# First attention layer: instruction order of the pipelined step on ScalarE, TensorE and VectorE, with the relative-index computation moved one item ahead

A Trainium2 kernel in raw Bass, reviewed for correctness before it was run.

## The reference

~~~python
import numpy as np
import jax
import jax.numpy as jnp
def _softmax(x, axis=-1):
    return jax.nn.softmax(x, axis=axis)
def _gelu(x):
    return jax.nn.gelu(x, approximate=True)
def _silu(x):
    return jax.nn.silu(x)
def _sigmoid(x):
    return jax.nn.sigmoid(x)
def _layernorm(x, axis=-1, eps=1e-05):
    m = jnp.mean(x, axis=axis, keepdims=True)
    v = jnp.var(x, axis=axis, keepdims=True)
    return (x - m) / jnp.sqrt(v + eps)
def _scatter_add(tgt, idx, src, axis=0):
    return tgt.at[idx].add(src)
def _segment_sum(src, seg, n):
    return jax.ops.segment_sum(src, seg, n)
kernel_name = 'mk_gnn_resnorm_d2_gnn_r8_c98f08'
def setup_inputs(seed: int=0):
    np.random.seed(seed)
    _w = jnp.asarray
    def _rec_inputs():
        import jax
        import jax.numpy as jnp
        _gk = jax.random.key(seed)
        x = -0.0003713 + 1 * jax.random.normal(jax.random.fold_in(_gk, 1), (6250, 128), jnp.float32)
        _s = jax.random.randint(jax.random.fold_in(_gk, 2), (100000,), 0, 6250, jnp.int32)
        _d = jax.random.randint(jax.random.fold_in(_gk, 3), (100000,), 0, 6250, jnp.int32)
        _loop = jnp.arange(6250, dtype=jnp.int32)
        src = jnp.concatenate([_s, _d, _loop])
        dst = jnp.concatenate([_d, _s, _loop])
        _o = jnp.argsort(dst, stable=True)
        src = src[_o]
        dst = dst[_o]
        edge_attr_32 = 0.000135552 + 1.00015 * jax.random.normal(jax.random.fold_in(_gk, 12), (206250, 32), jnp.float32)
        edge_attr_32_n2 = 0.000135552 + 1.00015 * jax.random.normal(jax.random.fold_in(_gk, 13), (206250, 32), jnp.float32)
        return (x, src, dst, edge_attr_32, edge_attr_32_n2)
    x, src, dst, edge_attr_32, edge_attr_32_n2 = _rec_inputs()
    def _L0_gnn_setup():
        import jax, jax.numpy as jnp
        import numpy as np
        N_NODES = 12500
        N_EDGES = 200000
        D = 128
        NEG_SLOPE = 0.2
        key = jax.random.key(seed)
        k1, k2, k3, k4, k5, k6 = jax.random.split(key, 6)
        x = jax.random.normal(k1, (N_NODES, D), dtype=jnp.float32)
        src = jax.random.randint(k2, (N_EDGES,), 0, N_NODES)
        dst = jax.random.randint(k3, (N_EDGES,), 0, N_NODES)
        W = jax.random.uniform(k4, (D, D), dtype=jnp.float32, minval=-1.0, maxval=1.0) / np.sqrt(D)
        a_left = jax.random.uniform(k5, (1, D), dtype=jnp.float32, minval=-1.0, maxval=1.0) / np.sqrt(D)
        a_right = jax.random.uniform(k6, (1, D), dtype=jnp.float32, minval=-1.0, maxval=1.0) / np.sqrt(D)
        return {'x': x, 'src': src, 'dst': dst, 'W': W, 'a_left': a_left, 'a_right': a_right}
    _L0_gnn_all = _L0_gnn_setup()
    _L0_gnn_in = {k: v for k, v in _L0_gnn_all.items() if k in ('W', 'a_left', 'a_right')}
    del _L0_gnn_all
    def _L1_gnn_setup():
        import jax, jax.numpy as jnp
        import numpy as np
        N_NODES = 12500
        N_EDGES = 200000
        NODE_DIM = 128
        EDGE_DIM = 32
        OUT_DIM = 128
        key = jax.random.key(seed)
        ks = jax.random.split(key, 8)
        x = jax.random.normal(ks[0], (N_NODES, NODE_DIM), dtype=jnp.float32)
        edge_index = jax.random.randint(ks[1], (2, N_EDGES), 0, N_NODES, dtype=jnp.int64)
        edge_attr = jax.random.normal(ks[2], (N_EDGES, EDGE_DIM), dtype=jnp.float32)
        edge_t = jax.random.normal(ks[3], (N_EDGES, EDGE_DIM), dtype=jnp.float32)
        in_m = NODE_DIM + 2 * EDGE_DIM
        Wm = jax.random.uniform(ks[4], (in_m, OUT_DIM), minval=-1.0, maxval=1.0) / np.sqrt(in_m)
        bm = jax.random.uniform(ks[5], (OUT_DIM,), minval=-1.0, maxval=1.0) / np.sqrt(in_m)
        Wr = jax.random.uniform(ks[6], (NODE_DIM, OUT_DIM), minval=-1.0, maxval=1.0) / np.sqrt(NODE_DIM)
        br = jax.random.uniform(ks[7], (OUT_DIM,), minval=-1.0, maxval=1.0) / np.sqrt(NODE_DIM)
        return {'x': x, 'edge_index': edge_index, 'edge_attr': edge_attr, 'edge_t': edge_t, 'Wm': Wm, 'bm': bm, 'Wr': Wr, 'br': br}
    _L1_gnn_all = _L1_gnn_setup()
    _L1_gnn_in = {k: v for k, v in _L1_gnn_all.items() if k in ('Wm', 'bm', 'Wr', 'br')}
    del _L1_gnn_all
    return {'x': x, 'src': src, 'dst': dst, 'edge_attr_32': edge_attr_32, 'edge_attr_32_n2': edge_attr_32_n2, 'L0_gnn_W': _L0_gnn_in['W'], 'L0_gnn_a_left': _L0_gnn_in['a_left'], 'L0_gnn_a_right': _L0_gnn_in['a_right'], 'L1_gnn_Wm': _L1_gnn_in['Wm'], 'L1_gnn_bm': _L1_gnn_in['bm'], 'L1_gnn_Wr': _L1_gnn_in['Wr'], 'L1_gnn_br': _L1_gnn_in['br']}
def reference(x, src, dst, edge_attr_32, edge_attr_32_n2, L0_gnn_W, L0_gnn_a_left, L0_gnn_a_right, L1_gnn_Wm, L1_gnn_bm, L1_gnn_Wr, L1_gnn_br):
    import jax
    import jax.numpy as jnp
    def _L0_gnn_ref(x, src, dst, W, a_left, a_right):
        import jax, jax.numpy as jnp
        import numpy as np
        N_NODES = 12500
        N_EDGES = 200000
        D = 128
        NEG_SLOPE = 0.2
        n = x.shape[0]
        h = x @ W.T
        e_l = h @ a_left.T
        e_r = h @ a_right.T
        e = e_l[src] + e_r[dst]
        e = jnp.where(e >= 0, e, NEG_SLOPE * e)
        e = e[:, 0]
        m = jax.ops.segment_max(e, dst, num_segments=n)
        m = jnp.where(jnp.isfinite(m), m, 0.0)
        ex = jnp.exp(e - m[dst])
        denom = jax.ops.segment_sum(ex, dst, num_segments=n)
        alpha = ex / jnp.maximum(denom[dst], 1e-38)
        msg = h[src] * alpha[:, None]
        out = jax.ops.segment_sum(msg, dst, num_segments=n)
        return out
    def _L1_gnn_ref(x, edge_index, edge_attr, edge_t, Wm, bm, Wr, br):
        import jax, jax.numpy as jnp
        import numpy as np
        N_NODES = 12500
        N_EDGES = 200000
        NODE_DIM = 128
        EDGE_DIM = 32
        OUT_DIM = 128
        row, col = (edge_index[0], edge_index[1])
        msg = jnp.concatenate([x[col], edge_attr, edge_t], axis=1)
        agg = jax.ops.segment_sum(msg, row, num_segments=x.shape[0])
        out = agg @ Wm + bm
        out = 0.5 * out + (x @ Wr + br)
        return out
    edge_index = jnp.stack([src, dst])
    x = _layernorm(x + _L0_gnn_ref(x, src, dst, L0_gnn_W, L0_gnn_a_left, L0_gnn_a_right), axis=-1)
    x = _layernorm(x + _L1_gnn_ref(x, edge_index, edge_attr_32, edge_attr_32_n2, L1_gnn_Wm, L1_gnn_bm, L1_gnn_Wr, L1_gnn_br), axis=-1)
    return x
_drawn_inputs = setup_inputs
def setup_inputs(seed=0):
    import zlib
    import numpy as np
    out = dict(_drawn_inputs(seed))
    spreads = {}
    factors = {'L0_gnn_a_right': 5.495, 'L1_gnn_bm': 4.885}
    for name, (base, spread) in spreads.items():
        noise = np.random.default_rng([zlib.crc32(name.encode()), seed]).standard_normal(out[name].shape)
        drawn = base * np.exp(spread * noise) if base else spread * noise
        out[name] = jnp.asarray(drawn.astype(out[name].dtype))
    for name, factor in factors.items():
        out[name] = (out[name] * factor).astype(out[name].dtype)
    return out
~~~

## The kernel before

This version passed the check below.

Parts that the change does not touch are left out, as marked.

~~~python
import concourse.bass as bass
from concourse import mybir
from contextlib import ExitStack
N = 6250
D = 128
E = 206250
FE = 64
P = 128
NB = (N + P - 1) // P
NBP = NB + 1
NP = NBP * P
PAD_NODE = NB * P
CH = 4
IT = CH * P
IT_BITS = IT.bit_length() - 1
EC = -(-(E + IT) // (P * 16)) * 16
EP = EC * P
SLOTS = 6
DEPTH = 3
K = -(-(E // IT + NB - DEPTH) // SLOTS) * SLOTS + DEPTH
KC = K + 2 * SLOTS
TW = D + 3
SW = D + 2
RW = D + 1
PARTS = 3
LAST = N - (NB - 1) * P
HG = 3
SKIP = float(1 << 22)
SLOPE = 0.2
EPS = 1e-5
LEAST = -1e30
MOST = 1e38
DST, SRC = 0, 1
assert K >= E // IT + NB and EP - IT >= E and K % SLOTS == DEPTH and KC <= 512 and IT == 1 << IT_BITS
f32, bf16, i32 = mybir.dt.float32, mybir.dt.bfloat16, mybir.dt.int32
ALU, ACT, AX = mybir.AluOpType, mybir.ActivationFunctionType, mybir.AxisListType
class Shared:
    pass
def at_least(eng, s, n):
    if not isinstance(n, int) or n > 0:
        eng.wait_ge(s, n)
def after(i, c, each):
    return i * each + each * (c // SLOTS + 1)
LOOPS = (K - DEPTH) // SLOTS
def skewed(eng, step, beside=None):
    for c in range(DEPTH):
        step(0, c)
# ... lines 48 to 59 left out
def ahead(eng, work):
# ... lines 61 to 65 left out
    for c in range(SLOTS, SLOTS + DEPTH):
        work(LOOPS - 1, c)
def item(i, c):
    return not isinstance(i, int) or 0 <= i * SLOTS + c < K
def setup_stage(nc, g, xn, xt, w, wt, a2, wm, wr, bm, br, src_h, dst_h):
    with ExitStack() as ctx:
        def sb(name, shape, dt=f32):
            return ctx.enter_context(nc.sbuf_tensor(name, shape, dt))
        def sem(name):
            return ctx.enter_context(nc.semaphore(name))
        HW = D + 2
# ... lines 77 to 101 left out
        ps = [ctx.enter_context(nc.psum_tensor(f"ps_s{i}", [P, 512], f32)) for i in range(8)]
# ... lines 103 to 128 left out
        def _(pool):
# ... lines 130 to 144 left out
            pool.memset(g.acc[:, :, :], 0.0).then_inc(s_const, 1)
            pool.memset(g.erm[:, :, 1:2], LEAST).then_inc(s_const, 1)
            pool.wait_ge(s_id, 3)
            pool.tensor_copy(g.identb[:, :], g.ident[:, :]).then_inc(s_const, 1)
            pool.wait_ge(s_const, 1)
            pool.tensor_copy(g.iotab[:, :], g.iota[:, 0:P]).then_inc(s_const, 1)
        @block.scalar
        def _(act):
            act.wait_ge(s_wx, 1)
            nc.scalar.activation(wx[:, D:HW], ps[7][:, 0:2], ACT.Copy).then_inc(s_wxc, 1)
            for i in range(groups):
                nb = min(HG, NBP - HG * i)
                act.wait_ge(s_h, i + 1)
                nc.scalar.activation(g.table[:, HG * i:HG * i + nb, 0:HW],
                                     ps[i % 4][:, 0:nb * HW].rearrange("p (b w) -> p b w", w=HW), ACT.Copy).then_inc(s_hc, 1)
        @block.tensor
        def _(pe):
            pe.wait_ge(s_ld, 160)
            nc.tensor.matmul(ps[7][:, 0:2], w_sb[:, :], a_sb[:, :], start=True, stop=True).then_inc(s_wx, 1)
            pe.wait_ge(s_wxc, 1)
            for i in range(groups):
# ... lines 166 to 171 left out
            pe.wait_ge(s_const, 2)
            nc.tensor.matmul(ps[6][0:1, 0:P], low[:, 0:1], g.ident[:, :], start=True, stop=True).then_inc(s_lowt, 1)
            pe.wait_ge(s_lowm, 1)
            nc.tensor.matmul(ps[6][:, P:P + 1], g.ones[0:1, :], low[0:1, 1:2], start=True, stop=True).then_inc(s_lowb, 1)
            pe.wait_ge(s_cnt, 1)
            nc.tensor.matmul(ps[4][:, 0:2 * NBP], g.ones[:, :], cnt[:, :, :].rearrange("p a b -> p (a b)"), start=True, stop=True)
            nc.tensor.matmul(ps[5][:, 0:NBP], tri[:, :], cnt[:, SRC, :], start=True, stop=True).then_inc(s_tot, 1)
            for a in range(2):
                pe.wait_ge(s_col, 1)
                at_least(pe, s_itc, a)
                nc.tensor.matmul(ps[0][:, 0:KC], c128[0:NB, :], past[0:NB, a, :], start=True, stop=True)
                nc.tensor.matmul(ps[1][0:1, 0:KC], col[0:NB, 2 * a + 1:2 * a + 2], past[0:NB, a, :], start=True, stop=True).then_inc(s_it, 1)
        @block.vector
        def _(dve):
# ... lines 186 to 212 left out
            with dve.Fori(0, NB) as b:
                for a, hi in enumerate((hi_dst, g.hi)):
                    dve.wait_ge(s_chain, b * 2 + chain[0] + a - 1)
                    nc.vector.tensor_scalar(here[:, a, :], hi[:, :], g.iota[:, bass.ds(b, 1)], 0.0, ALU.is_equal, ALU.add,
                                            accum_out=cnt[:, a, bass.ds(b, 1)]).then_inc(s_chain, 1)
            chain[0] += 2 * NB
            dve.wait_ge(s_chain, chain[0])
# ... lines 220 to 222 left out
            link(nc.vector.tensor_scalar(toti[:, :, :], tot[:, :, :], float(IT - 1), None, ALU.add))
            link(nc.vector.tensor_scalar(toti[:, :, :], toti[:, :, :], IT_BITS, None, ALU.arith_shift_right))
            link(nc.vector.tensor_copy(nit[:, :, :], toti[:, :, :]))
            for a in range(2):
                link(nc.vector.tensor_tensor_scan(itend[:, a, :], g.ones[:, 0:NBP], nit[:, a, :], 0.0, ALU.mult, ALU.add))
            link(nc.vector.tensor_tensor_scan(run[:, SRC, :], g.ones[:, 0:NBP], tot[:, SRC, :], 0.0, ALU.mult, ALU.add))
            link(nc.vector.tensor_tensor(before[:, :], run[:, SRC, :], tot[:, SRC, :], ALU.subtract))
            link(nc.vector.tensor_tensor(g.off[:, 0:NBP], before[:, :], ps[5][:, 0:NBP], ALU.add))
            link(nc.vector.scalar_tensor_tensor(dlt[:, :, :], nit[:, :, :], -float(IT), tot[:, :, :], ALU.mult, ALU.add))
            for a in range(2):
                for i, t in enumerate((itend, dlt)):
                    link(nc.vector.scalar_tensor_tensor(junk[:, :], t[:, a, :], 1.0, g.ident[:, 0:NBP], ALU.mult, ALU.mult,
                                                        accum_out=col[:, 2 * a + i:2 * a + i + 1]))
                link(nc.vector.tensor_scalar(past[:, a, :], g.iota[:, 0:KC], col[:, 2 * a:2 * a + 1], None, ALU.is_ge))
            nc.vector.tensor_copy(low[:, 3:4], col[:, 0:1]).then_inc(s_col, 1)
            for a, cap in ((DST, EP - IT), (SRC, E)):
                dve.wait_ge(s_it, a + 1)
                link(nc.vector.tensor_copy(g.b128[:, a, :], ps[0][:, 0:KC]))
                link(nc.vector.tensor_scalar(g.bt[:, a, :], g.b128[0:1, a, :], 1.0 / P, None, ALU.mult))
                link(nc.vector.scalar_tensor_tensor(e0f[:, a, :], g.iota[0:1, 0:KC], float(IT), ps[1][0:1, 0:KC], ALU.mult, ALU.add))
                nc.vector.tensor_scalar(g.e0t[:, a, :], e0f[:, a, :], float(cap), None, ALU.min).then_inc(s_itc, 1)
def first_layer_stage(nc, g, meta_h):
    with ExitStack() as ctx:
        def sb(name, shape, dt=f32):
            return ctx.enter_context(nc.sbuf_tensor(name, shape, dt))
        def sem(name):
            return ctx.enter_context(nc.semaphore(name))
        def bank(name, dt=f32):
            return ctx.enter_context(nc.psum_tensor(name, [P, CH * P], dt))
        meta = sb("meta1", [P, SLOTS, CH, 2], i32)
        rows = sb("rows", [P, SLOTS, CH, TW])
        rel = sb("rel1", [P, 2, CH])
        hot = sb("hot1", [P, DEPTH, CH, P], bf16)
        hot_t = sb("hot_t1", [P, 2, CH * P])
        seen = sb("seen", [P, 2, CH * P], bf16)
        wgt = sb("wgt", [P, 2, CH, P])
        mx = sb("mx", [P, 2, 5])
        sc = sb("sc", [P, 2, 4, CH])
        fade = sb("fade", [P, DEPTH, 1])
        here = sb("here1", [P, EC], bf16)
        scan = sb("scan", [P, EC])
        posi = sb("posi", [P, EC], i32)
        ps_t = [bank(f"ps_t{i}", bf16) for i in range(2)]
        ps_x = [bank(f"ps_x{i}") for i in range(2)]
        ps_o = [bank(f"ps_o{i}") for i in range(2)]
        ps_e = [bank(f"ps_e{i}") for i in range(2)]
        meta_in = [sem(f"meta_in{i}") for i in range(SLOTS)]
        gathered = [sem(f"gathered{i}") for i in range(SLOTS)]
        (s_rel, s_hot, s_turned, s_hot_t, s_spread, s_max, s_sum, s_leaky, s_m, s_grown, s_kept, s_picked, s_z, s_lz,
         s_q, s_p, s_wgt, s_out, s_fade, s_acc, s_pass, s_here, s_scan, s_pos, s_posi, s_stored) = (
            sem(f"l1_{n}") for n in ("rel", "hot", "turned", "hot_t", "spread", "max", "sum", "leaky", "m",
                                     "grown", "kept", "picked", "z", "lz", "q", "p", "wgt", "out", "fade", "acc", "pass",
                                     "here", "scan", "pos", "posi", "stored"))
        block = ctx.enter_context(nc.Block())
        @block.sync
        def _(sp):
            def load(i, c):
                s, k = c % SLOTS, i * SLOTS + c
                e0 = sp.value_load(g.e0t[0:1, DST, bass.ds(k, 1)], min_val=0, max_val=EP - IT)
                at_least(sp, s_rel, k - SLOTS + 1)
                at_least(sp, s_out, k - SLOTS + 1)
                sp.dma_start(meta[:, s, :, :], meta_h[bass.ds(e0, IT), :].rearrange("(p j) w -> p j w", p=P)).then_inc(meta_in[s], 16)
            ahead(sp, load)
            sp.wait_ge(s_posi, 1)
            sp.dma_start(g.pos_d.rearrange("(p c) -> p c", p=P), posi[:, :]).then_inc(s_stored, 16)
            sp.wait_ge(s_stored, 16)
        @block.gpsimd
        def _(pool):
            def gather(i, c):
                s, k = c % SLOTS, i * SLOTS + c
                pool.wait_ge(meta_in[s], after(i, c, 16))
                at_least(pool, s_out, k - SLOTS + 1)
                pool.sem_inc(s_pass, 1)
                for j in range(CH):
                    pool.indirect_dma_start(out=rows[:, s, j, :], out_offset=None, in_=g.table_d,
                                            in_offset=bass.IndirectOffsetOnAxis(ap=meta[:, s, j, 0:1], axis=0)).then_inc(gathered[s], 16)
            ahead(pool, gather)
        @block.scalar
        def _(act):
            def step(i, c):
                k = i * SLOTS + c
                if item(i, c - 2):
                    act.wait_ge(s_q, k - 1)
                    at_least(act, s_wgt, k - 3)
                    nc.scalar.activation(sc[:, c % 2, 3, :], sc[:, c % 2, 2, :], ACT.Exp).then_inc(s_p, 1)
                if item(i, c - 1):
                    act.wait_ge(s_grown, k)
                    at_least(act, s_acc, k - 3)
                    nc.scalar.activation(fade[:, (c - 1) % DEPTH, :], mx[:, (c - 1) % 2, 4:5], ACT.Exp).then_inc(s_fade, 1)
                if item(i, c):
                    act.wait_ge(s_turned, k + 1)
                    at_least(act, s_picked, k - 1)
                    at_least(act, s_max, k - 1)
                    nc.scalar.activation(hot_t[:, c % 2, :], ps_t[c % 2][:, :], ACT.Copy).then_inc(s_hot_t, 1)
            skewed(act, step)
        @block.tensor
        def _(pe):
            def step(i, c):
                k = i * SLOTS + c
                u, v = c % 2, (c - 1) % 2
                b = pe.value_load(g.bt[0:1, DST, bass.ds(k - 1, 1)], min_val=0, max_val=NB) if item(i, c - 1) else None
                if item(i, c):
                    pe.wait_ge(gathered[c % SLOTS], after(i, c, 16 * CH))
                    at_least(pe, s_max, k - 1)
                    for j in range(CH):
                        parts = rows[:, c % SLOTS, j, SW:TW].bitcast(bf16)
                        for h in range(2):
                            mm = nc.tensor.matmul(ps_x[u][:, j * P:(j + 1) * P], parts[:, h:h + 1].to_broadcast([P, P]), g.identb[:, :],
                                                  start=h == 0, stop=h == 1)
                    mm.then_inc(s_spread, 1)
                if b is not None:
                    pe.wait_ge(s_kept, k)
                    pe.wait_ge(s_hot_t, k)
                    at_least(pe, s_q, k - 2)
                    for j in range(CH):
                        mm = nc.tensor.matmul(ps_e[v][:, 2 * j:2 * j + 2], hot_t[:, v, j * P:(j + 1) * P], g.erm[:, bass.ds(b, 1), :], start=True, stop=True)
                    mm.then_inc(s_picked, 1)
                if item(i, c):
                    pe.wait_ge(s_hot, k + 1)
                    at_least(pe, s_hot_t, k - 1)
                    for j in range(CH):
                        mm = nc.tensor.transpose(ps_t[u][:, j * P:(j + 1) * P], hot[:, c % DEPTH, j, :], g.identb[:, :])
                    mm.then_inc(s_turned, 1)
                if item(i, c - 2):
                    pe.wait_ge(s_wgt, k - 1)
                    at_least(pe, s_acc, k - 3)
                    for j in range(CH):
                        mm = nc.tensor.matmul(ps_o[u][:, 0:SW], wgt[:, u, j, :], rows[:, (c - 2) % SLOTS, j, 0:SW], start=j == 0, stop=j == CH - 1)
                    mm.then_inc(s_out, 1)
            skewed(pe, step)
        @block.vector
        def _(dve):
            def block_of(i, c):
                if not item(i, c):
                    return None
                return bass.ds(dve.value_load(g.bt[0:1, DST, bass.ds(i * SLOTS + c, 1)], min_val=0, max_val=NB), 1)
            def place(b):
                at_least(dve, s_pos, b)
                nc.vector.tensor_scalar(here[:, :], g.hi[:, :], g.iota[:, bass.ds(b, 1)], None, ALU.is_equal).then_inc(s_here, 1)
                dve.wait_ge(s_here, b + 1)
                nc.vector.tensor_tensor_scan(scan[:, :], g.onesb[:, :], here[:, :], g.off[:, bass.ds(b, 1)], ALU.mult, ALU.add).then_inc(s_scan, 1)
                dve.wait_ge(s_scan, b + 1)
                dve.sem_inc(s_pass, 1)
                nc.vector.copy_predicated(g.pos[:, :], here[:, :].bitcast(mybir.dt.uint16), scan[:, :]).then_inc(s_pos, 1)
            def step(i, c):
                k = i * SLOTS + c
                u, v = c % 2, (c - 1) % 2
                s2 = (c - 2) % SLOTS
                b1, b3 = block_of(i, c - 1), block_of(i, c - 3)
                one, two = item(i, c - 1), item(i, c - 2)
                er_m = ps_e[u][:, 0:2 * CH].rearrange("p (j w) -> p j w", w=2)
                if two:
                    dve.wait_ge(s_picked, k - 1)
                    nc.vector.tensor_tensor(sc[:, u, 0, :], rows[:, s2, :, D], er_m[:, :, 0], ALU.add).then_inc(s_z, 1)
                if one:
                    dve.wait_ge(s_spread, k)
                    dve.wait_ge(s_hot_t, k)
                    at_least(dve, s_max, k - 2)
                    dve.sem_inc(s_pass, 1)
                    nc.vector.tensor_tensor_reduce(seen[:, v, :], ps_x[v][:, :], hot_t[:, v, :], 1.0, 0.0, ALU.mult, ALU.max,
                                                   mx[:, v, 0:1]).then_inc(s_max, 1)
                if two:
                    dve.wait_ge(s_z, k - 1)
                    nc.vector.scalar_tensor_tensor(sc[:, u, 1, :], sc[:, u, 0, :], SLOPE, sc[:, u, 0, :], ALU.mult, ALU.max).then_inc(s_lz, 1)
                if one:
                    dve.wait_ge(s_max, k)
                    nc.vector.tensor_tensor(mx[:, v, 1:2], mx[:, v, 0:1], g.ermin[:, b1, 0], ALU.add).then_inc(s_sum, 1)
                if two:
                    dve.wait_ge(s_lz, k - 1)
                    at_least(dve, s_p, k - 3)
                    nc.vector.tensor_tensor(sc[:, u, 2, :], sc[:, u, 1, :], er_m[:, :, 1], ALU.subtract).then_inc(s_q, 1)
                if one:
                    dve.wait_ge(s_sum, k)
                    nc.vector.scalar_tensor_tensor(mx[:, v, 2:3], mx[:, v, 1:2], SLOPE, mx[:, v, 1:2], ALU.mult, ALU.max).then_inc(s_leaky, 1)
                if item(i, c):
                    dve.wait_ge(meta_in[c % SLOTS], after(i, c, 16))
                    at_least(dve, s_hot, k - 1)
                    nc.vector.tensor_scalar(rel[:, u, :], meta[:, c % SLOTS, :, 1], g.b128[:, DST, bass.ds(k, 1)], None, ALU.subtract).then_inc(s_rel, 1)
                if one:
                    dve.wait_ge(s_leaky, k)
                    at_least(dve, s_kept, k - 1)
                    nc.vector.tensor_tensor(mx[:, v, 3:4], mx[:, v, 2:3], g.erm[:, b1, 1], ALU.max).then_inc(s_m, 1)
                if item(i, c):
                    dve.wait_ge(s_rel, k + 1)
                    at_least(dve, s_wgt, k - 2)
                    at_least(dve, s_turned, k - 2)
                    for j in range(CH):
                        hot_j = nc.vector.tensor_scalar(hot[:, c % DEPTH, j, :], g.iotab[:, :], rel[:, u, j:j + 1], None, ALU.is_equal)
                    hot_j.then_inc(s_hot, 1)
                if one:
                    dve.wait_ge(s_m, k)
                    at_least(dve, s_fade, k - 2)
                    nc.vector.tensor_tensor(mx[:, v, 4:5], g.erm[:, b1, 1], mx[:, v, 3:4], ALU.subtract).then_inc(s_grown, 1)
                if b3 is not None:
                    dve.wait_ge(s_out, k - 2)
                    dve.wait_ge(s_fade, k - 2)
                    at_least(dve, s_acc, k - 3)
                    nc.vector.scalar_tensor_tensor(g.acc[:, b3, :], g.acc[:, b3, :], fade[:, c % DEPTH, :],
                                                   ps_o[v][:, 0:SW].unsqueeze(1), ALU.mult, ALU.add).then_inc(s_acc, 1)
                if one:
                    dve.wait_ge(s_grown, k)
                    at_least(dve, s_picked, k - 1)
                    nc.vector.tensor_tensor(g.erm[:, b1, 1], g.erm[:, b1, 1], mx[:, v, 3:4], ALU.max).then_inc(s_kept, 1)
                if two:
                    dve.wait_ge(s_p, k - 1)
                    at_least(dve, s_out, k - 3)
                    nc.vector.scalar_tensor_tensor(wgt[:, u, :, :], sc[:, u, 3, :].unsqueeze(2).to_broadcast([P, CH, P]), MOST,
                                                   hot[:, (c - 2) % DEPTH, :, :], ALU.min, ALU.mult).then_inc(s_wgt, 1)
            skewed(dve, step, beside=place)
            dve.wait_ge(s_pos, NB)
            nc.vector.tensor_scalar(posi[:, :], g.pos[:, :], -1.0, None, ALU.add).then_inc(s_posi, 1)
def norm_stage(nc, g, val, name, first):
    with ExitStack() as ctx:
        tmp = ctx.enter_context(nc.sbuf_tensor(f"{name}_tmp", [P, NB, D], f32))
        st = ctx.enter_context(nc.sbuf_tensor(f"{name}_st", [P, 5, NB], f32))
        s_sq, s_root, s_v, s_var, s_centred = (
            ctx.enter_context(nc.semaphore(f"{name}_{n}")) for n in ("sq", "root", "v", "var", "centred"))
        block = ctx.enter_context(nc.Block())
        @block.scalar
        def _(act):
            act.wait_ge(s_centred, 1)
            nc.scalar.activation(tmp[:, :, :], val[:, 0:NB, :], ACT.Square).then_inc(s_sq, 1)
            act.wait_ge(s_var, 1)
            nc.scalar.activation(st[:, 3, :], st[:, 2, :], ACT.Sqrt).then_inc(s_root, 1)
        @block.vector
        def _(dve):
            chain = [0]
            def link(ins):
                chain[0] += 1
                ins.then_inc(s_v, 1)
                dve.wait_ge(s_v, chain[0])
            def spread(i):
                return st[:, i, :].unsqueeze(2).to_broadcast([P, NB, D])
            v = val[:, 0:NB, :]
            if first:
                link(nc.vector.tensor_scalar(st[:, 0, :], g.acc[:, 0:NB, SW - 1], 1e-38, None, ALU.max))
                link(nc.vector.reciprocal(st[:, 1, :], st[:, 0, :]))
                link(nc.vector.tensor_tensor(tmp[:, :, :], g.acc[:, 0:NB, 0:D], spread(1), ALU.mult))
                link(nc.vector.tensor_tensor(v, v, tmp[:, :, :], ALU.add))
            link(nc.vector.tensor_reduce(st[:, 0, :], v, axis=AX.X, op=ALU.add))
            link(nc.vector.tensor_scalar(st[:, 1, :], st[:, 0, :], 1.0 / D, None, ALU.mult))
            nc.vector.tensor_tensor(v, v, spread(1), ALU.subtract).then_inc(s_centred, 1)
            dve.wait_ge(s_sq, 1)
            link(nc.vector.tensor_reduce(st[:, 0, :], tmp[:, :, :], axis=AX.X, op=ALU.add))
            nc.vector.tensor_scalar(st[:, 2, :], st[:, 0, :], 1.0 / D, EPS, ALU.mult, ALU.add).then_inc(s_var, 1)
            dve.wait_ge(s_root, 1)
            link(nc.vector.reciprocal(st[:, 4, :], st[:, 3, :]))
            nc.vector.tensor_tensor(v, v, spread(4), ALU.mult)
def project_stage(nc, g):
    with ExitStack() as ctx:
        def sem(name):
            return ctx.enter_context(nc.semaphore(name))
        turned = ctx.enter_context(nc.sbuf_tensor("turned", [P, 2, P], f32))
        rest = ctx.enter_context(nc.sbuf_tensor("rest", [P, 2, P], f32))
        ps_t = [ctx.enter_context(nc.psum_tensor(f"ps_f{i}", [P, 512], f32)) for i in range(2)]
        ps_y = [ctx.enter_context(nc.psum_tensor(f"ps_y{i}", [P, 512], f32)) for i in range(2)]
        ps_r = [ctx.enter_context(nc.psum_tensor(f"ps_r{i}", [P, 512], f32)) for i in range(2)]
        s_half, s_bias, s_turned, s_cp, s_y, s_a, s_b, s_r, s_c, s_sum = (
            sem(f"pj_{n}") for n in ("halved", "bias", "turned", "copied", "y", "part_a", "part_b", "rest", "part_c", "sum"))
        block = ctx.enter_context(nc.Block())
        @block.scalar
        def _(act):
            nc.scalar.activation(g.wmr[:, 0:D], g.wmr[:, 0:D], ACT.Copy, scale=0.5).then_inc(s_half, 1)
            nc.scalar.activation(g.wm2[:, :], g.wm2[:, :], ACT.Copy, scale=0.5).then_inc(s_half, 1)
            for b in range(NB + 1):
                u, v = b % 2, (b - 1) % 2
                if b < NB:
                    act.wait_ge(s_turned, b + 1)
                    at_least(act, s_y, b - 1)
                    nc.scalar.activation(turned[:, u, :], ps_t[u][:, 0:P], ACT.Copy).then_inc(s_cp, 1)
                if b > 0:
                    act.wait_ge(s_y, b)
                    nc.scalar.activation(g.parts[:, b - 1, 0, :], ps_y[v][:, 0:D], ACT.Copy).then_inc(s_a, 1)
                    act.wait_ge(s_r, b)
                    nc.scalar.activation(g.parts[:, b - 1, 1, :], rest[:, v, :], ACT.Copy).then_inc(s_b, 1)
        @block.tensor
        def _(pe):
            pe.wait_ge(s_half, 2)
            pe.wait_ge(s_bias, 1)
            for b in range(NB + 1):
                u, v = b % 2, (b - 1) % 2
                if b < NB:
                    at_least(pe, s_cp, b - 1)
                    nc.tensor.transpose(ps_t[u][:, 0:P], g.x[:, b, :], g.ident[:, :]).then_inc(s_turned, 1)
                if b > 0:
                    pe.wait_ge(s_cp, b)
# ... lines 509 to 511 left out
                    nc.tensor.matmul(ps_r[v][:, 0:D], turned[:, v, :], g.wmr[:, D:2 * D], start=True, stop=False)
                    nc.tensor.matmul(ps_r[v][:, 0:D], g.ones[0:1, :], g.brow[:, 2, :], start=False, stop=True).then_inc(s_y, 1)
        @block.vector
        def _(dve):
            nc.vector.scalar_tensor_tensor(g.brow[:, 2, :], g.brow[:, 0, :], 0.5, g.brow[:, 1, :], ALU.mult, ALU.add).then_inc(s_bias, 1)
            for b in range(NB):
                u = b % 2
                dve.wait_ge(s_y, b + 1)
                nc.vector.tensor_tensor(g.sums[:, b, :], g.x[:, b, :], ps_r[u][:, 0:D], ALU.add).then_inc(s_sum, 1)
                dve.wait_ge(s_a, b + 1)
                at_least(dve, s_c, b - 1)
                nc.vector.tensor_tensor(rest[:, u, :], ps_y[u][:, 0:D], g.parts[:, b, 0, :], ALU.subtract).then_inc(s_r, 1)
                dve.wait_ge(s_b, b + 1)
                nc.vector.tensor_tensor(g.parts[:, b, 2, :], rest[:, u, :], g.parts[:, b, 1, :], ALU.subtract).then_inc(s_c, 1)
            nc.vector.memset(g.parts[:, NB, :, :], 0.0)
            nc.vector.memset(g.sums[:, NB, :], 0.0)
def record_stage(nc, g, meta_h, feat_h):
    with ExitStack() as ctx:
        def sb(name, shape, dt=f32):
            return ctx.enter_context(nc.sbuf_tensor(name, shape, dt))
        def sem(name):
            return ctx.enter_context(nc.semaphore(name))
# ... lines 534 to 542 left out
        ps_t = [ctx.enter_context(nc.psum_tensor(f"ps_h{i}", [P, 512], bf16)) for i in range(2)]
        ps_g = [ctx.enter_context(nc.psum_tensor(f"ps_g{i}", [P, 512], f32)) for i in range(2)]
# ... lines 545 to 550 left out
        def _(sp):
            def load(i, c):
                s, k = c % SLOTS, i * SLOTS + c
                e0 = sp.value_load(g.e0t[0:1, DST, bass.ds(k, 1)], min_val=0, max_val=EP - IT)
                if not isinstance(i, int) or c >= SLOTS:
                    sp.wait_ge(scattered[s], after(i, c - SLOTS, 16 * CH))
                sp.dma_start(meta[:, s, :, :], meta_h[bass.ds(e0, IT), :].rearrange("(p j) w -> p j w", p=P)).then_inc(edge_in[s], 16)
                sp.dma_start(posn[:, s, :], g.pos_d[bass.ds(e0, IT)].rearrange("(p j) -> p j", p=P)).then_inc(edge_in[s], 16)
                sp.dma_start(feat[:, s, :], feat_h[:, bass.ds(e0, IT)]).then_inc(edge_in[s], 16)
            ahead(sp, load)
            for s in range(SLOTS):
# ... lines 562 to 575 left out
        @block.scalar
        def _(act):
            def step(i, c):
                k = i * SLOTS + c
                if item(i, c):
                    act.wait_ge(s_turned, k + 1)
                    at_least(act, s_got, k - 1)
                    nc.scalar.activation(hot_t[:, c % 2, :], ps_t[c % 2][:, :], ACT.Copy).then_inc(s_hot_t, 1)
                if item(i, c - 1):
                    act.wait_ge(s_got, k)
                    act.wait_ge(edge_in[(c - 1) % SLOTS], after(i, c - 1, 48))
                    nc.scalar.activation(rec[:, (c - 1) % SLOTS, :, 0:D], ps_g[(c - 1) % 2][:, :].rearrange("p (j n) -> p j n", n=P),
                                         ACT.Copy).then_inc(s_rec, 1)
            skewed(act, step)
        @block.tensor
        def _(pe):
            def step(i, c):
# ... lines 593 to 595 left out
                if item(i, c):
                    pe.wait_ge(s_hot, k + 1)
                    at_least(pe, s_hot_t, k - 1)
                    for j in range(CH):
                        mm = nc.tensor.transpose(ps_t[u][:, j * P:(j + 1) * P], hot[:, u, j, :], g.identb[:, :])
                    mm.then_inc(s_turned, 1)
                if b is not None:
                    pe.wait_ge(s_hot_t, k)
                    at_least(pe, s_rec, k - 2)
                    for j in range(CH):
# ... lines 606 to 608 left out
                        mm = nc.tensor.matmul(to_j, feat[:, (c - 1) % SLOTS, j:IT:CH], g.wm2[:, :], start=False, stop=True)
                    mm.then_inc(s_got, 1)
            skewed(pe, step)
        @block.vector
        def _(dve):
            def step(i, c):
# ... lines 615 to 617 left out
                u, s = c % 2, c % SLOTS
                dve.wait_ge(edge_in[s], after(i, c, 48))
                at_least(dve, s_hot, k - 1)
                nc.vector.tensor_scalar(rel[:, u, :], meta[:, s, :, 1], g.b128[:, DST, bass.ds(k, 1)], None, ALU.subtract).then_inc(s_rel, 1)
                nc.vector.tensor_copy(rec[:, s, :, RW - 1], meta[:, s, :, 0]).then_inc(s_src, 1)
                dve.wait_ge(s_rel, k + 1)
                at_least(dve, s_to, k - 1)
                nc.vector.scalar_tensor_tensor(far[:, u, 0, :], rel[:, u, :], -(P - 1.0), rel[:, u, :], ALU.add, ALU.mult).then_inc(s_far, 1)
                at_least(dve, s_turned, k - 1)
                for j in range(CH):
                    hot_j = nc.vector.tensor_scalar(hot[:, u, j, :], g.iotab[:, :], rel[:, u, j:j + 1], None, ALU.is_equal)
                hot_j.then_inc(s_hot, 1)
                dve.wait_ge(s_far, k + 1)
                nc.vector.tensor_scalar(far[:, u, 1, :], far[:, u, 0, :], 0.0, SKIP, ALU.is_gt, ALU.mult).then_inc(s_out_of, 1)
                dve.wait_ge(s_out_of, k + 1)
                nc.vector.tensor_tensor(to[:, s, :], posn[:, s, :], far[:, u, 1, :], ALU.add).then_inc(s_to, 1)
            skewed(dve, step)
def sum_stage(nc, g):
    with ExitStack() as ctx:
        def sb(name, shape, dt=f32):
            return ctx.enter_context(nc.sbuf_tensor(name, shape, dt))
        def sem(name):
            return ctx.enter_context(nc.semaphore(name))
# ... lines 641 to 643 left out
        ps_a = [ctx.enter_context(nc.psum_tensor(f"ps_a{i}", [P, 512], f32)) for i in range(2)]
# ... lines 645 to 648 left out
        def _(sp):
            def load(i, c):
                s, k = c % SLOTS, i * SLOTS + c
                e0 = sp.value_load(g.e0t[0:1, SRC, bass.ds(k, 1)], min_val=0, max_val=E)
                at_least(sp, s_sum, k - SLOTS + 1)
                sp.dma_start(rec[:, s, :, :], g.rec_d[bass.ds(e0, IT), :].rearrange("(p j) w -> p j w", p=P)).then_inc(rec_in[s], 16)
            ahead(sp, load)
        @block.tensor
        def _(pe):
            def step(i, c):
# ... lines 659 to 661 left out
                u, s = c % 2, c % SLOTS
                pe.wait_ge(s_hot, k + 1)
                at_least(pe, s_acc, k - 1)
                for j in range(CH):
                    mm = nc.tensor.matmul(ps_a[u][:, 0:D], hot[:, u, j, :], rec[:, s, j, 0:D], start=j == 0, stop=j == CH - 1)
                mm.then_inc(s_sum, 1)
            skewed(pe, step)
        @block.vector
        def _(dve):
            def step(i, c):
# ... lines 672 to 674 left out
                if item(i, c):
                    dve.wait_ge(rec_in[s], after(i, c, 16))
                    at_least(dve, s_hot, k - 1)
                    nc.vector.tensor_scalar(rel[:, u, :], rec[:, s, :, RW - 1], g.b128[:, SRC, bass.ds(k, 1)], None, ALU.subtract).then_inc(s_rel, 1)
                    dve.wait_ge(s_rel, k + 1)
                    at_least(dve, s_sum, k - 1)
                    nc.vector.tensor_tensor(hot[:, u, :, :], g.iota[:, 0:P].unsqueeze(1).to_broadcast([P, CH, P]),
                                            rel[:, u, :].unsqueeze(2).to_broadcast([P, CH, P]), ALU.is_equal).then_inc(s_hot, 1)
                if b is not None:
                    dve.wait_ge(s_sum, k)
                    at_least(dve, s_acc, k - 1)
                    nc.vector.tensor_tensor(g.sums[:, b, :], g.sums[:, b, :], ps_a[v][:, 0:D].unsqueeze(1), ALU.add).then_inc(s_acc, 1)
            skewed(dve, step)
def gnn_two_layers(nc, xn, xt, w, wt, a2, wm, wr, bm, br, src_h, dst_h, meta_h, feat_h, out):
    with ExitStack() as ctx:
        def sb(name, shape, dt=f32):
            return ctx.enter_context(nc.sbuf_tensor(name, shape, dt))
        g = Shared()
        g.table_d = nc.dram_tensor("node_table", (NP, TW), f32).ap()
        g.pos_d = nc.dram_tensor("edge_position", (EP,), i32).ap()
        g.rec_d = nc.dram_tensor("records", (E + IT, RW), f32).ap()
# ... lines 696 to 716 left out
        with ExitStack() as early:
            g.hi = early.enter_context(nc.sbuf_tensor("hi_src", [P, EC], bf16))
            g.onesb = early.enter_context(nc.sbuf_tensor("onesb", [P, EC], bf16))
            g.pos = early.enter_context(nc.sbuf_tensor("pos", [P, EC], f32))
            g.off = early.enter_context(nc.sbuf_tensor("off", [P, NBP], f32))
# ... lines 722 to 728 left out
        s_out = ctx.enter_context(nc.semaphore("stored"))
# ... lines 730 to 735 left out
def kernel(x, src, dst, edge_attr_32, edge_attr_32_n2, L0_gnn_W, L0_gnn_a_left, L0_gnn_a_right,
# ... lines 737 to 739 left out
    from concourse.bass_utils import run_bass_kernel_spmd
    def rows(a, n, fill):
        a = np.asarray(a)
        return np.concatenate([a, np.full((n - len(a),) + a.shape[1:], fill, a.dtype)])
# ... lines 744 to 755 left out
    args = [nc.dram_tensor(n, a.shape, mybir.dt.from_np(a.dtype), kind="ExternalInput").ap() for n, a in ins.items()]
    args.append(nc.dram_tensor("out", (N, D), f32, kind="ExternalOutput").ap())
# ... lines 758 to 761 left out
~~~

## The change

The change shortens the dependent chain through one pipelined step of the first layer. Each engine now begins a step with the work that the other engines wait for: VectorE builds the one-hot matrix, TensorE transposes it and ScalarE copies the transpose out of PSUM, before the softmax arithmetic of the older items. So that the one-hot can start at once, its relative indices are computed a step early by a helper `within`, called for item k+1 near the end of step k and once up front for item 0. The remaining VectorE operations are interleaved so that the max chain and the weight chain hide each other's latency.

~~~diff
--- before.py
+++ after.py
@@ -300,28 +300,34 @@
         @block.scalar
         def _(act):
             def step(i, c):
                 k = i * SLOTS + c
+                if item(i, c):
+                    act.wait_ge(s_turned, k + 1)
+                    at_least(act, s_picked, k - 1)
+                    at_least(act, s_max, k - 1)
+                    nc.scalar.activation(hot_t[:, c % 2, :], ps_t[c % 2][:, :], ACT.Copy).then_inc(s_hot_t, 1)
                 if item(i, c - 2):
                     act.wait_ge(s_q, k - 1)
                     at_least(act, s_wgt, k - 3)
                     nc.scalar.activation(sc[:, c % 2, 3, :], sc[:, c % 2, 2, :], ACT.Exp).then_inc(s_p, 1)
                 if item(i, c - 1):
                     act.wait_ge(s_grown, k)
                     at_least(act, s_acc, k - 3)
                     nc.scalar.activation(fade[:, (c - 1) % DEPTH, :], mx[:, (c - 1) % 2, 4:5], ACT.Exp).then_inc(s_fade, 1)
-                if item(i, c):
-                    act.wait_ge(s_turned, k + 1)
-                    at_least(act, s_picked, k - 1)
-                    at_least(act, s_max, k - 1)
-                    nc.scalar.activation(hot_t[:, c % 2, :], ps_t[c % 2][:, :], ACT.Copy).then_inc(s_hot_t, 1)
             skewed(act, step)
         @block.tensor
         def _(pe):
             def step(i, c):
                 k = i * SLOTS + c
                 u, v = c % 2, (c - 1) % 2
                 b = pe.value_load(g.bt[0:1, DST, bass.ds(k - 1, 1)], min_val=0, max_val=NB) if item(i, c - 1) else None
+                if item(i, c):
+                    pe.wait_ge(s_hot, k + 1)
+                    at_least(pe, s_hot_t, k - 1)
+                    for j in range(CH):
+                        mm = nc.tensor.transpose(ps_t[u][:, j * P:(j + 1) * P], hot[:, c % DEPTH, j, :], g.identb[:, :])
+                    mm.then_inc(s_turned, 1)
                 if item(i, c):
                     pe.wait_ge(gathered[c % SLOTS], after(i, c, 16 * CH))
                     at_least(pe, s_max, k - 1)
                     for j in range(CH):
@@ -336,14 +342,8 @@
                     at_least(pe, s_q, k - 2)
                     for j in range(CH):
                         mm = nc.tensor.matmul(ps_e[v][:, 2 * j:2 * j + 2], hot_t[:, v, j * P:(j + 1) * P], g.erm[:, bass.ds(b, 1), :], start=True, stop=True)
                     mm.then_inc(s_picked, 1)
-                if item(i, c):
-                    pe.wait_ge(s_hot, k + 1)
-                    at_least(pe, s_hot_t, k - 1)
-                    for j in range(CH):
-                        mm = nc.tensor.transpose(ps_t[u][:, j * P:(j + 1) * P], hot[:, c % DEPTH, j, :], g.identb[:, :])
-                    mm.then_inc(s_turned, 1)
                 if item(i, c - 2):
                     pe.wait_ge(s_wgt, k - 1)
                     at_least(pe, s_acc, k - 3)
                     for j in range(CH):
@@ -363,63 +363,68 @@
                 nc.vector.tensor_tensor_scan(scan[:, :], g.onesb[:, :], here[:, :], g.off[:, bass.ds(b, 1)], ALU.mult, ALU.add).then_inc(s_scan, 1)
                 dve.wait_ge(s_scan, b + 1)
                 dve.sem_inc(s_pass, 1)
                 nc.vector.copy_predicated(g.pos[:, :], here[:, :].bitcast(mybir.dt.uint16), scan[:, :]).then_inc(s_pos, 1)
+            def within(i, c):
+                k = i * SLOTS + c
+                dve.wait_ge(meta_in[c % SLOTS], after(i, c, 16))
+                at_least(dve, s_hot, k - 1)
+                nc.vector.tensor_scalar(rel[:, c % 2, :], meta[:, c % SLOTS, :, 1], g.b128[:, DST, bass.ds(k, 1)], None, ALU.subtract).then_inc(s_rel, 1)
             def step(i, c):
                 k = i * SLOTS + c
                 u, v = c % 2, (c - 1) % 2
                 s2 = (c - 2) % SLOTS
                 b1, b3 = block_of(i, c - 1), block_of(i, c - 3)
                 one, two = item(i, c - 1), item(i, c - 2)
                 er_m = ps_e[u][:, 0:2 * CH].rearrange("p (j w) -> p j w", w=2)
-                if two:
-                    dve.wait_ge(s_picked, k - 1)
-                    nc.vector.tensor_tensor(sc[:, u, 0, :], rows[:, s2, :, D], er_m[:, :, 0], ALU.add).then_inc(s_z, 1)
+                if isinstance(i, int) and i * SLOTS + c == 0:
+                    within(i, c)
+                if item(i, c):
+                    dve.wait_ge(s_rel, k + 1)
+                    at_least(dve, s_wgt, k - 2)
+                    at_least(dve, s_turned, k - 2)
+                    for j in range(CH):
+                        hot_j = nc.vector.tensor_scalar(hot[:, c % DEPTH, j, :], g.iotab[:, :], rel[:, u, j:j + 1], None, ALU.is_equal)
+                    hot_j.then_inc(s_hot, 1)
                 if one:
                     dve.wait_ge(s_spread, k)
                     dve.wait_ge(s_hot_t, k)
                     at_least(dve, s_max, k - 2)
                     dve.sem_inc(s_pass, 1)
                     nc.vector.tensor_tensor_reduce(seen[:, v, :], ps_x[v][:, :], hot_t[:, v, :], 1.0, 0.0, ALU.mult, ALU.max,
                                                    mx[:, v, 0:1]).then_inc(s_max, 1)
                 if two:
+                    dve.wait_ge(s_picked, k - 1)
+                    nc.vector.tensor_tensor(sc[:, u, 0, :], rows[:, s2, :, D], er_m[:, :, 0], ALU.add).then_inc(s_z, 1)
+                if one:
+                    dve.wait_ge(s_max, k)
+                    nc.vector.tensor_tensor(mx[:, v, 1:2], mx[:, v, 0:1], g.ermin[:, b1, 0], ALU.add).then_inc(s_sum, 1)
+                if two:
                     dve.wait_ge(s_z, k - 1)
                     nc.vector.scalar_tensor_tensor(sc[:, u, 1, :], sc[:, u, 0, :], SLOPE, sc[:, u, 0, :], ALU.mult, ALU.max).then_inc(s_lz, 1)
                 if one:
-                    dve.wait_ge(s_max, k)
-                    nc.vector.tensor_tensor(mx[:, v, 1:2], mx[:, v, 0:1], g.ermin[:, b1, 0], ALU.add).then_inc(s_sum, 1)
+                    dve.wait_ge(s_sum, k)
+                    nc.vector.scalar_tensor_tensor(mx[:, v, 2:3], mx[:, v, 1:2], SLOPE, mx[:, v, 1:2], ALU.mult, ALU.max).then_inc(s_leaky, 1)
                 if two:
                     dve.wait_ge(s_lz, k - 1)
                     at_least(dve, s_p, k - 3)
                     nc.vector.tensor_tensor(sc[:, u, 2, :], sc[:, u, 1, :], er_m[:, :, 1], ALU.subtract).then_inc(s_q, 1)
                 if one:
-                    dve.wait_ge(s_sum, k)
-                    nc.vector.scalar_tensor_tensor(mx[:, v, 2:3], mx[:, v, 1:2], SLOPE, mx[:, v, 1:2], ALU.mult, ALU.max).then_inc(s_leaky, 1)
-                if item(i, c):
-                    dve.wait_ge(meta_in[c % SLOTS], after(i, c, 16))
-                    at_least(dve, s_hot, k - 1)
-                    nc.vector.tensor_scalar(rel[:, u, :], meta[:, c % SLOTS, :, 1], g.b128[:, DST, bass.ds(k, 1)], None, ALU.subtract).then_inc(s_rel, 1)
-                if one:
                     dve.wait_ge(s_leaky, k)
                     at_least(dve, s_kept, k - 1)
                     nc.vector.tensor_tensor(mx[:, v, 3:4], mx[:, v, 2:3], g.erm[:, b1, 1], ALU.max).then_inc(s_m, 1)
-                if item(i, c):
-                    dve.wait_ge(s_rel, k + 1)
-                    at_least(dve, s_wgt, k - 2)
-                    at_least(dve, s_turned, k - 2)
-                    for j in range(CH):
-                        hot_j = nc.vector.tensor_scalar(hot[:, c % DEPTH, j, :], g.iotab[:, :], rel[:, u, j:j + 1], None, ALU.is_equal)
-                    hot_j.then_inc(s_hot, 1)
-                if one:
-                    dve.wait_ge(s_m, k)
-                    at_least(dve, s_fade, k - 2)
-                    nc.vector.tensor_tensor(mx[:, v, 4:5], g.erm[:, b1, 1], mx[:, v, 3:4], ALU.subtract).then_inc(s_grown, 1)
                 if b3 is not None:
                     dve.wait_ge(s_out, k - 2)
                     dve.wait_ge(s_fade, k - 2)
                     at_least(dve, s_acc, k - 3)
                     nc.vector.scalar_tensor_tensor(g.acc[:, b3, :], g.acc[:, b3, :], fade[:, c % DEPTH, :],
                                                    ps_o[v][:, 0:SW].unsqueeze(1), ALU.mult, ALU.add).then_inc(s_acc, 1)
+                if one:
+                    dve.wait_ge(s_m, k)
+                    at_least(dve, s_fade, k - 2)
+                    nc.vector.tensor_tensor(mx[:, v, 4:5], g.erm[:, b1, 1], mx[:, v, 3:4], ALU.subtract).then_inc(s_grown, 1)
+                if item(i, c + 1):
+                    within(i, c + 1)
                 if one:
                     dve.wait_ge(s_grown, k)
                     at_least(dve, s_picked, k - 1)
                     nc.vector.tensor_tensor(g.erm[:, b1, 1], g.erm[:, b1, 1], mx[:, v, 3:4], ALU.max).then_inc(s_kept, 1)
~~~

## The check

The check is the build for the chip, then a run in the instruction-level simulator with its race detector on. The run must end, and the outputs must be finite and agree with the reference within bounds. The ways it can end:

A. it passes
B. a data race: two accesses to the same memory (SBUF, PSUM or DRAM) that nothing orders, a PSUM bank conflict among them
C. a semaphore race: a wait that different increments can meet, or an increment or clear that is not ordered with a wait and can change what the wait sees
D. deadlock or hang: instructions wait on each other for ever, whether the build finds the cycle, the simulator stops, or the run times out
E. NaN or inf turns up in an output or on the way
F. wrong values: finite, but they differ from the reference by more than the check allows
G. a read of memory that was never written or still holds another tile's data, or an access out of bounds
H. the build refuses the kernel: no space, an operand or instruction that the hardware rules do not allow, or a check of the builder such as low-precision accumulation
I. the chip stops the program with an error

## The review, before the run

The sizes first. `E // IT` is 402 and NB is 49, so K = 453, LOOPS = 75 and KC = 465. Items run from 0 to 452. `skewed` runs steps 0 to 2 with integer indices. Its body is partly hidden, but `LOOPS = (K - DEPTH) // SLOTS` implies 75 symbolic trips with c from 3 to 8, then integer tail steps.

**Look-ahead at the end of the loop (least trust).** The new call is `if item(i, c + 1): within(i, c + 1)`.
- `item` returns True for any non-integer i. That was safe while steps only looked back (c, c-1, c-2, c-3), because symbolic steps cover items 3 to 452.
- In the last trip i = 74 and c = 8, so k = 452. The guard is still True and `within(74, 9)` runs for item 453, which does not exist.
- It executes `dve.wait_ge(meta_in[c % SLOTS], after(i, c, 16))`. This is slot 3, and the value is 74·16 + 16·(9//6 + 1) = 1216.
- `meta_in[3]` is raised only by `load` under `ahead`, whose visible tail `for c in range(SLOTS, SLOTS + DEPTH): work(LOOPS - 1, c)` ends at item 74·6 + 8 = 452.
- Slot 3 receives items 3, 9, …, 447. That is 75 loads, so the semaphore ends at 1200.

No later instruction raises it. VectorE stops before `kept` and `wgt` of step 452. `s_posi` is then never raised and the sync engine waits on it for ever. Only a peeled last trip in the hidden lines would avoid this, and nothing suggests one.

**Earlier deadlock in steady state.** Tracing step k shows no cycle.
- VectorE `hot(k)` needs `rel(k)` from the step before, `wgt(k-3)` and `turned(k-3)`.
- `max(k-1)` needs `spread(k-1)` and `hot_t(k-1)`, both from step k-1 of the other engines.
- `wgt(k-2)` needs `p(k-2)`. ScalarE now places that after `hot_t(k)`, which needs `transpose(k)`, which needs `hot(k)`, issued at the top of the same VectorE step.
- `picked(k-2)` needs `kept(k-2)` from step k-1.

**`rel`.** Two slots. `within(k+1)` waits for `s_hot >= k`, so `hot(k-1)` has finished reading that slot. `hot(k)` waits for `s_rel >= k + 1`. The prologue produces items 0 to 3, and step 3 consumes item 3. Parity and slot agree over the wrap from c = 9 to c = 3.

**`hot`.** Three slots, guarded by `s_wgt >= k-2` and `s_turned >= k-2`. Safe.

**`hot_t`.** The ScalarE write waits for `picked` and `max` of item k-2. Safe.

**`ps_t`.** `transpose(k)` waits for `hot_t(k-2)`. It no longer follows TensorE's wait for `hot_t(k-1)`, so for k = 1 and 2, before `hot(k)` stands behind a wait for `p(k-3)`, it may overlap the read of the other `ps_t` tensor. This matters only if the two bf16 tensors share a PSUM bank. `record_stage` already has the same overlap on tensors of the same shape and dtype, and that version passed.

**`ps_x`, `ps_e`, `ps_o`.** Their guards (`s_max >= k-1`, `s_q >= k-2`, `s_acc >= k-3`) are unchanged and still cover the reader two items back.

**`mx`, `sc`, `fade`, `erm`, `acc`.** Each moved operation keeps its own waits. `kept` still waits for `grown` and `picked`, so `erm` is not overwritten under a reader.

**`meta`.** `load` waits for `s_rel` and `s_out` of the slot's previous item. Computing `rel` earlier does not weaken the `s_out` condition that protects the gather.

**Indices.** `g.b128` at 453 lies inside KC = 465, so the extra call is no bounds error and the build has no reason to refuse it.

**Numerics.** The same operations use the same operands per item, so values do not change.

Chances: A 5%, B 4%, C 1%, D 87%, E 0.5%, F 1%, G 1%, H 0.5%, I 0%.

Forecast: D.

## The result

The version deadlocked.

~~~text
DeadlockException: Deadlock detected!
simulate(): machine quiescent with 5 timeline(s) still parked — deadlock:
  core 0 I-1390: parked on SemWait { wait: SyncWait { sync_type: semaphore, id: 145, ant_name: Some("l1_kept"), wait_mode: sem_ge_reg, wait_value: None, wait_reg: Some("PE_tmp_1320") }, receive_overhead_ns: 12 }
  core 0 I-2649: parked on SemWait { wait: SyncWait { sync_type: semaphore, id: 126, ant_name: Some("meta_in3"), wait_mode: sem_ge_reg, wait_value: None, wait_reg: Some("DVE_tmp_2388") }, receive_overhead_ns: 11 }
  core 0 I-2795: parked on SemWait { wait: SyncWait { sync_type: semaphore, id: 96, ant_name: Some("barrier_Pool_Activation_PE_DVE_SP_gather"), wait_mode: sem_ge_imm, wait_value: Some(4), wait_reg: None }, receive_overhead_ns: 8 }
  core 0 I-635: parked on SemWait { wait: SyncWait { sync_type: semaphore, id: 159, ant_name: Some("l1_posi"), wait_mode: sem_ge_imm, wait_value: Some(1), wait_reg: None }, receive_overhead_ns: 0 }
  core 0 I-987: parked on SemWait { wait: SyncWait { sync_type: semaphore, id: 149, ant_name: Some("l1_q"), wait_mode: sem_ge_imm, wait_value: Some(452), wait_reg: None }, receive_overhead_ns: 4 }
  The program has branches, so an instruction said to be still to come may never run.
  Core 0: DVE is stuck at I-2649 (EventSemaphore, just before kernel.py:371): meta_in3 (Sem126) is 1200 and must be >= 1216. Everything found on this core that adds to it has run; SP I-537 (DMACopy, kernel.py:284) is the last in program order.
  Core 0: ACT is stuck at I-987 (EventSemaphore, just before kernel.py:312): l1_q (Sem149) is 451 and must be >= 452. DVE I-2181 (TensorTensor, kernel.py:410) adds 1 on each pass of its loop, and DVE is stuck in that loop at I-2649; 7 more instructions would add to it.
  Core 0: PL is stuck at I-2795 (EventSemaphore, just after kernel.py:297): barrier_Pool_Activation_PE_DVE_SP_gather (Sem96) is 0 and must be >= 4. PE I-2788 (Drain, just after kernel.py:350) would add 1, but comes 33 instructions after I-1390, where PE is stuck; 27 more instructions would add to it.
  Core 0: SP is stuck at I-635 (DMACopy, kernel.py:287): l1_posi (Sem159) is 0 and must be >= 1. DVE I-2780 (TensorScalarPtr, kernel.py:438) would add 1, but comes 56 instructions after I-2649, where DVE is stuck.
  Core 0: PE is stuck at I-1390 (EventSemaphore, just before kernel.py:344): l1_kept (Sem145) is 451 and must be >= 452. DVE I-2219 (TensorTensor, kernel.py:430) adds 1 on each pass of its loop, and DVE is stuck in that loop at I-2649; 6 more instructions would add to it.
~~~

## The repair

A later version passed the same check. Against the failing version:

~~~diff
--- before.py
+++ after.py
@@ -277,18 +277,19 @@
         @block.sync
         def _(sp):
             def load(i, c):
                 s, k = c % SLOTS, i * SLOTS + c
                 e0 = sp.value_load(g.e0t[0:1, DST, bass.ds(k, 1)], min_val=0, max_val=EP - IT)
                 at_least(sp, s_rel, k - SLOTS + 1)
                 at_least(sp, s_out, k - SLOTS + 1)
                 sp.dma_start(meta[:, s, :, :], meta_h[bass.ds(e0, IT), :].rearrange("(p j) w -> p j w", p=P)).then_inc(meta_in[s], 16)
             ahead(sp, load)
+            load(LOOPS - 1, SLOTS + DEPTH)
             sp.wait_ge(s_posi, 1)
             sp.dma_start(g.pos_d.rearrange("(p c) -> p c", p=P), posi[:, :]).then_inc(s_stored, 16)
             sp.wait_ge(s_stored, 16)
         @block.gpsimd
         def _(pool):
             def gather(i, c):
                 s, k = c % SLOTS, i * SLOTS + c
                 pool.wait_ge(meta_in[s], after(i, c, 16))
                 at_least(pool, s_out, k - SLOTS + 1)
~~~

## Why

The fault is the look-ahead call on VectorE, `if item(i, c + 1):` followed by `within(i, c + 1)`. The guard is `return not isinstance(i, int) or 0 <= i * SLOTS + c < K`, which is True for every non-integer `i`. The old steps looked only at c, c-1, c-2 and c-3, so inside the loop that True was always right. Looking one item forward breaks this on the last trip.

The numbers: K = 453 and LOOPS = 75, so the last loop step has i = 74 and c = 8, which is item 452. The call becomes `within(74, 9)` for item 453, and no such item exists. Its first wait is `dve.wait_ge(meta_in[c % SLOTS], after(i, c, 16))`. The slot is 9 % 6 = 3 and the value is 74·16 + 16·(9 // 6 + 1) = 1184 + 32 = 1216.

The semaphore `meta_in[3]` is raised only by `load` on the sync engine. Its tail `for c in range(SLOTS, SLOTS + DEPTH)` ends at `work(LOOPS - 1, 8)`, item 452. Slot 3 therefore receives items 3, 9, …, 447, which is 75 loads and 75·16 = 1200. The tool reports these figures: `meta_in3 (Sem126) is 1200 and must be >= 1216. Everything found on this core that adds to it has run`. It also places VectorE inside its loop, with the wait value in a register.

This is not a cycle. On the sync engine, every `load` stands before `sp.wait_ge(s_posi, 1)`, and all of them have run. On VectorE, the unmet wait stands in step 452, before that step's `kept` and `wgt` and before the final `posi`. The other stalls follow from it:

- TensorE in step 452 waits for `s_kept` at 452. VectorE has done `kept` in steps 1 to 451, so the count is 451.
- ScalarE in step 453 waits for `s_q` at k - 1 = 452. VectorE has done `q` in steps 2 to 452, which is 451.
- The sync engine waits for `s_posi`, which VectorE raises only after its loop.
- GpSimd has issued its gathers and waits at the block's closing barrier.

The repair adds one line, `load(LOOPS - 1, SLOTS + DEPTH)`. This is `load(74, 9)`: slot 3, item 453, and it lifts `meta_in[3]` to 1216. Its own waits are `s_rel` and `s_out` at 453 - 6 + 1 = 448. Both are met before VectorE stops: `s_rel` then stands at 453, and the `acc` of step 450 already waits for `s_out` at 448. The index 453 lies below KC = 465, and `e0t` is capped at `EP - IT`, so the read stays in bounds.

The line supplies the missing increment, so it is a cure and not a silenced check. The relative indices of item 453 are computed and never used: in tail step 453 `item(i, c)` is False, so no one-hot reads `rel`. The cost is one unneeded DMA and one unneeded VectorE subtraction, with their waits. The repair keeps the reordering on all three engines as it was and passed, so the reordering was not the cause.

Another cure would keep `within` from running for item 453, by peeling the last loop step (not run). The run does not settle whether the new order is faster.

## On a chip

It would do harm on a chip: the wait asks for 1216 and the program adds only 1200, so VectorE would never go on and the execute would time out. This rests on the counts in the code and on the Trainium skill's "Debugging Trainium Hangs", which names unsatisfiable semaphore waits as a cause of kernel hangs; no chip run is shown.

## The review in hindsight

The review named the place, the cause and the letter. The deciding step was to ask what `item(i, c + 1)` returns when `i` is a loop variable, and then to follow i = 74 and c = 8 into `after(74, 9, 16)`. That gave 1216 against 75 loads and 1200, the two numbers the tool printed.

It also treated the part of `skewed` that is left out as the one thing that could overturn the finding: "Only a peeled last trip in the hidden lines would avoid this". The run closes that point, since VectorE is stuck inside its loop on a wait whose value is in a register.

Its step-by-step trace found no cycle in steady state, and the repaired version, with the same order, passed. The bound in its remark on `g.b128`, index 453 inside KC = 465, also holds for the `e0t` read of the repair's extra load. No real flaw stands out.

## What to carry to other kernels

When work in a software-pipelined loop is moved one item ahead, evaluate its guard on the last trip of the loop with real numbers. A guard that is always true for a symbolic index can be right for looking back, where the first trip starts late enough, and still be wrong for looking forward on the last trip. For each wait the moved work carries, compare the largest value asked for with the total of all increments. Where the wait asks for more, either extend the producer to the extra item, after checking that item's addresses and waits, or stop the consumer one item earlier.
